# A change to a kernel

A Trainium2 kernel in raw Bass. Each change is traced through the code before it is run; then its result is given, and at the end why.

## The inputs

From the reference program:

~~~python
kernel_name = 'mk_prb_d1_jaxref_r4_57c1df'
_drawn_inputs = setup_inputs
def setup_inputs(seed: int=0):
    np.random.seed(seed)
    _w = jnp.asarray
    def _L0_attn_setup():
        import jax, jax.numpy as jnp
        import numpy as np
        HEADS = 16
        DIM_HEAD = 64
        B, T, C = (4, 512, 256)
        def apply_rope(x):
            d = x.shape[-1]
            seq_len = x.shape[1]
            inv_freq = 1.0 / 10000.0 ** (jnp.arange(0, d, 2, dtype=jnp.float32) / d)
            pos = jnp.arange(seq_len, dtype=jnp.float32)
            ang = pos[:, None] * inv_freq[None, :]
            sin = jnp.sin(ang)[None]
            cos = jnp.cos(ang)[None]
            x1, x2 = (x[..., 0::2], x[..., 1::2])
            rot = jnp.stack([x1 * cos - x2 * sin, x1 * sin + x2 * cos], axis=-1)
            return rot.reshape(x.shape)
        key = jax.random.key(seed)
        ks = jax.random.split(key, 6)
        inner = HEADS * DIM_HEAD
        w = 0.02
        return {'x': jax.random.normal(ks[0], (B, T, C), dtype=jnp.float32), 'Wq': jax.random.normal(ks[1], (C, inner), dtype=jnp.float32) * w, 'Wk': jax.random.normal(ks[2], (C, inner), dtype=jnp.float32) * w, 'Wv': jax.random.normal(ks[3], (C, inner), dtype=jnp.float32) * w, 'Wo': jax.random.normal(ks[4], (inner, C), dtype=jnp.float32) * w, 'bo': jnp.zeros((C,), dtype=jnp.float32)}
    _L0_attn_in = _L0_attn_setup()
    def _L0_ffn_setup():
        import jax, jax.numpy as jnp
        import numpy as np
        B, S, D, E, H, K = (64, 512, 256, 32, 1024, 8)
        key = jax.random.key(seed)
        k0, k1, k2, k3 = jax.random.split(key, 4)
        x = jax.random.normal(k0, (B, S, D), jnp.float32)
        gate_w = jax.random.normal(k1, (E, D), jnp.float32) * (1.0 / np.sqrt(D))
        gate_b = jnp.zeros((E,), jnp.float32)
        w1 = jax.random.normal(k2, (E, D + 1, H), jnp.float32) * (1.0 / np.sqrt(D + 1))
        w2 = jax.random.normal(k3, (E, H + 1, D), jnp.float32) * (1.0 / np.sqrt(H + 1))
        return {'x': x, 'gate_w': gate_w, 'gate_b': gate_b, 'w1': w1, 'w2': w2}
    _L0_ffn_in = _L0_ffn_setup()
    _d = {'L0_attn_x': _L0_attn_in['x'], 'L0_attn_Wq': _L0_attn_in['Wq'], 'L0_attn_Wk': _L0_attn_in['Wk'], 'L0_attn_Wv': _L0_attn_in['Wv'], 'L0_attn_Wo': _L0_attn_in['Wo'], 'L0_attn_bo': _L0_attn_in['bo'], 'L0_ffn_gate_w': _L0_ffn_in['gate_w'], 'L0_ffn_gate_b': _L0_ffn_in['gate_b'], 'L0_ffn_w1': _L0_ffn_in['w1'], 'L0_ffn_w2': _L0_ffn_in['w2']}
    _x0 = _d['L0_attn_x']
    _d['L0_attn_x'] = jax.random.normal(jax.random.fold_in(jax.random.key(seed), 1), (4, 1024, 256), dtype=_x0.dtype)
    del _x0
    return _d
def setup_inputs(seed=0):
    import zlib
    import numpy as np
    out = dict(_drawn_inputs(seed))
    spreads = {'L0_attn_bo': (0.0, 0.1), 'L0_ffn_gate_b': (0.0, 0.1)}
    factors = {'L0_attn_Wq': 8.0, 'L0_attn_Wk': 8.0, 'L0_attn_Wv': 3.311, 'L0_attn_Wo': 3.303}
    for name, (base, spread) in spreads.items():
        noise = np.random.default_rng([zlib.crc32(name.encode()), seed]).standard_normal(out[name].shape)
        drawn = base * np.exp(spread * noise) if base else spread * noise
        out[name] = jnp.asarray(drawn.astype(out[name].dtype))
    for name, factor in factors.items():
        out[name] = (out[name] * factor).astype(out[name].dtype)
    return out
~~~

## The kernel

This version passes the check below. Parts that the changes do not touch are left out, as marked.

~~~python
from contextlib import ExitStack
import concourse.bass as bass
from concourse import mybir
F32 = mybir.dt.float32
F32R = mybir.dt.float32r
BF16 = mybir.dt.bfloat16
ALU = mybir.AluOpType
ACT = mybir.ActivationFunctionType
AX_X = mybir.AxisListType.X
B, T, C = 4, 1024, 256
HEADS, DH = 16, 64
INNER = HEADS * DH
E, TOPK, HID = 32, 8, 1024
P128 = 128
NT = T // P128
KT = C // P128
PAIRS = HEADS // 2
BANK = 512
N = B * PAIRS
SCALE = DH ** -0.5
EPS = 1e-5
MASKED = -1.0e30
USED = -3.0e38
Q4 = HID // 4
GE = 4
# ... lines 26 to 28 left out
    pool.affine_select(out=ap, in_=ap, compare_op=ALU.not_equal, fill=1.0, base=0,
                       pattern=[[-1, ap.shape[-1]]], channel_multiplier=1).then_inc(sem, 1)
GROUPS = 6
MOE = 6
STAT = 10
CHUNKS = [(0, j) for j in range(4)] + [(1, j) for j in range(NT)]
def fill_of(P, g):
    if g in (2, 3):
        unit, half = ((P + 1) // 2, 0) if P % 2 else (P // 2, 1)
        return ("v", unit, 4 * half + 2 * (g - 2)) if 0 <= unit < N // 2 else None
    kind, pair, c = {0: ("q", P + 1, 1), 1: ("k", P + 1, 1), 4: ("k", P + 2, 0), 5: ("q", P + 2, 0)}[g]
    return (kind, pair, c) if 0 <= pair < N else None
# ... lines 41 to 55 left out
        P, g = 0, g - 4
# ... lines 57 to 62 left out
def slots_of(P, g):
# ... lines 64 to 71 left out
    return [s for s in slots if s[0] != "layer1" or g > 2 and s[1] < E // GE]
def outputs_of(P, g):
    y, p = divmod(P, PAIRS)
    if MOE + E // GE <= P <= MOE + E // GE + 1:
# ... lines 76 to 92 stand in the diff
def normalise_of(P, g):
    if g == 0 and 0 < P <= N:
        return 2 * (P - 1) + 1
    return 2 * P if g == 2 and 0 <= P < N else None
STAGES = [(-1, 4), (-1, 5)] + [(P, g) for P in range(N + 1) for g in range(GROUPS)]
FIRST_FILLS = [("k", 0, 0), ("q", 0, 0), ("v", 0, 0), ("q", 0, 1), ("k", 0, 1), ("v", 0, 2)]
FIRST_MAXIMA = maxima_of(-1, 2)[1] + maxima_of(-1, 3)[1]
FILL = {f: n for n, f in enumerate(FIRST_FILLS + [fill_of(P, g) for P, g in STAGES if fill_of(P, g)])}
# ... lines 101 to 121 left out
def attend_block(nc, x, wq, wk, wv, wo, bo, gate_w, gate_b, w1, w2, rot_cos, rot_sin, out):
    PTS = 4
# ... lines 124 to 135 left out
    with ExitStack() as ctx:
        def sb(name, shape, dt=F32):
            return ctx.enter_context(nc.sbuf_tensor(name, shape, dt))
        def ps(name, shape):
            return ctx.enter_context(nc.psum_tensor(name, shape, F32))
        def sem(name):
            return ctx.enter_context(nc.semaphore(name))
        with nc.sbuf_tensor("t_w1t", [P128, 2, KT, HID], F32) as w1t, nc.sbuf_tensor("t_w2t", [P128, 2, 4, 2, C], F32) as w2t:
            pass
        with nc.sbuf_tensor("t_xn", [P128, B, NT, C], F32) as xn:
# ... lines 146 to 149 left out
        woh = sb("t_woh", [P128, 2, PAIRS, C], F32R)
        oh = sb("t_oh", [P128, 2, PAIRS, P128], F32R)
        ol = sb("t_ol", [P128, 2, PAIRS, P128], F32R)
        with nc.sbuf_tensor("t_wsp", [P128, T], F32) as wsp, nc.sbuf_tensor("t_oe", [P128, C], F32) as oe, \
                nc.sbuf_tensor("t_xin", [P128, 2, C], F32) as xin, nc.sbuf_tensor("t_xb", [P128, 2, C], F32) as xb, \
                nc.sbuf_tensor("t_yt", [P128, 2, C], F32) as yt:
# ... lines 156 to 158 left out
        with ExitStack() as first:
# ... lines 160 to 177 left out
            nmax = early(first, "t_nmax", [P128, 1])
# ... lines 179 to 182 left out
        with nc.sbuf_tensor("t_WT", [P128, NT, P128], F32) as WT:
            pass
        part = sb("t_part", [P128, GE, C])
        with nc.sbuf_tensor("t_L", [P128, T], F32) as L:
            pass
# ... lines 188 to 193 stand in the diff
        wraw = sb("t_wraw", [P128, KT, 2 * P128])
# ... lines 195 to 197 left out
        HI = sb("t_HI", [P128, 2, 2, T], F32R)
# ... lines 199 to 203 left out
        D = sb("t_D", [P128, 2, 4, P128], F32R)
        PT = sb("t_PT", [P128, PTS, 2, BANK])
# ... lines 206 to 210 left out
        with nc.sbuf_tensor("t_gT", [P128, B, KT, P128], F32) as gT, nc.sbuf_tensor("t_gw", [E, C], F32) as gw, \
                nc.sbuf_tensor("t_one", [P128, P128], F32) as one, nc.sbuf_tensor("t_pad", [P128, BANK + P128], F32), \
                nc.sbuf_tensor("t_gThl", [P128, 2, B, KT, P128], F32R) as gThl, \
                nc.sbuf_tensor("t_xs", [P128, 2, 2, KT, BANK], F32R) as xs:
            pass
        with nc.sbuf_tensor("t_pad2", [P128, 4, T], F32), nc.sbuf_tensor("t_Lr", [P128, T], F32) as Lr, \
                nc.sbuf_tensor("t_taken", [P128, T], F32) as taken, nc.sbuf_tensor("t_Ex", [P128, T], F32) as Ex, \
                nc.sbuf_tensor("t_Wt", [P128, T], F32) as Wt:
            pass
        OT = sb("t_OT", [P128, PAIRS, T])
        mgT = sb("t_mgT", [P128, KT, B, E + GE])
        bob = sb("t_bob", [P128, C])
# ... lines 223 to 234 stand in the diff
        def raw_of(r):
# ... lines 236 to 249 left out
        proj_done = sem("t_proj_done")
# ... lines 251 to 279 left out
        o_done = sem("t_o_done")
        zeroed = sem("t_zeroed")
        x0_loaded = [sem(f"t_x0_loaded{c}") for c in range(2)]
        xb_loaded = [sem(f"t_xb_loaded{b}") for b in range(1, B)]
# ... lines 284 to 292 left out
        mask_made = sem("t_mask_made")
# ... lines 294 to 296 left out
        g_copied = sem("t_g_copied")
        g_hi = sem("t_g_hi")
# ... lines 299 to 314 left out
        os_loaded = [sem(f"t_os_loaded{i}") for i in range(4)]
# ... lines 316 to 324 left out
        wo_loaded = sem("t_wo_loaded")
        wo_hi = sem("t_wo_hi")
        wo_lo = sem("t_wo_lo")
        oh_done = sem("t_oh_done")
        ol_done = sem("t_ol_done")
        moe_loaded = sem("t_moe_loaded")
        x_loaded = [sem(f"t_x_loaded{i}") for i in range(2)]
# ... lines 332 to 341 stand in the diff
        def unit_bank(u):
            return (pC, pB)[u][:, 1, :]
        def units_before(s):
            return sum(t in UNITS_AT for t in STAGES[:s])
# ... lines 346 to 356 left out
        def out_bank(t):
            return (pC, pB)[t % 2][:, 1, 0:C]
# ... lines 359 to 370 left out
        def _(sp):
# ... lines 372 to 389 left out
            def load_x(y, t):
                sp.dma_start(xin[:, t % 2, :], x[y, t * P128:(t + 1) * P128, :]).then_inc(x_loaded[t % 2], 16)
# ... lines 392 to 413 left out
            def store_recip(n):
                sp.wait_ge(recip_done, n + 1)
                sp.dma_start(r_s[n % 2].rearrange("(p e) -> p e", p=P128), rcomp[:, n % 2, :]).then_inc(recip_stored, 16)
# ... lines 417 to 436 left out
            def start_output(y):
                if y == 0:
                    sp.wait_ge(slot_done, len(SLOT))
                    sp.wait_ge(part_stored, E // GE * 64)
                    sp.wait_ge(wsp_stored, 16)
                else:
                    sp.wait_ge(y_mm, y * NT)
                for j in range(4):
                    sp.dma_start(wsp[j * E:(j + 1) * E, :], wsp_s[y, :, :]).then_inc(moe_loaded, 16)
                sp.dma_start(oe[:, :], o_s[y, :, :, :].rearrange("j e c -> (j e) c")).then_inc(moe_loaded, 16)
                for t in range(2):
                    if y > 0:
                        sp.wait_ge(xb_done, y * NT - 1 + t)
                    load_x(y, t)
# ... lines 451 to 483 left out
            after_weights(("qk", 1))
            sp.wait_ge(zeroed, 2)
            load_b1(0)
            for s, (P, g) in enumerate(STAGES):
# ... lines 488 to 496 stand in the diff
                    sp.wait_ge(raw_done, r + 1)
                    if r >= EARLY + 2:
# ... lines 499 to 507 stand in the diff
                w = weights_of(*STAGES[s - 1]) if s else None
# ... lines 509 to 517 left out
                if g == 0 and P % 2 and PAIRS // 2 <= unit < N // 2:
                    sp.wait_ge(wv_stored, PAIRS // 2 * 16)
                    sp.wait_ge(proj_done, FILL["v", unit - 1, 6] + 1)
                    sp.dma_start(wvs[:, :, :, :].bitcast(F32), wv_s[unit % (PAIRS // 2)]).then_inc(wv_loaded, 16)
                if (P, g) == (MOE - 1, 1):
                    sp.wait_ge(zeroed, 3)
# ... lines 524 to 531 stand in the diff
                    sp.dma_start(o0_s[n // 2, :, n % 2 * BANK:(n % 2 + 1) * BANK],
                                 OT[:, ot_slot(n // 2), n % 2 * BANK:(n % 2 + 1) * BANK]).then_inc(o0_stored, 16)
                if s and STAGES[s - 1] in UNITS_AT:
                    u = UNITS_AT[STAGES[s - 1]]
# ... lines 536 to 542 left out
                        sp.dma_start(wsp_s.rearrange("b e t -> (b e) t"), Wt[:, :]).then_inc(wsp_stored, 16)
                if (P, g) == (MOE + E // GE - 1, 1):
                    sp.wait_ge(slot_done, SLOT["layer1", E // GE - 1, GE - 1] + 1)
                    sp.dma_start(wot[:, :, :], wo.rearrange("(k p) n -> p k n", p=P128)).then_inc(wo_loaded, 16)
                if (P, g) == (N - PAIRS + 1, 3):
                    sp.wait_ge(y_mm, (B - 1) * NT)
                    sp.dma_start(wot[:, :, :], wo.rearrange("(k p) n -> p k n", p=P128)).then_inc(wo_loaded, 16)
                for t in tiles_ahead(P, g):
                    if t >= 4:
                        sp.wait_ge(y_mm, t - 3)
                    if t == 0:
# ... lines 554 to 567 stand in the diff
                r = ROPE[f]
# ... lines 569 to 575 left out
            def accumulate(P, c, j):
# ... lines 577 to 583 left out
                if j == 1:
# ... lines 585 to 591 left out
                    pool.tensor_tensor(a[:, :, off:], first[:, :, off:], pt, ALU.add).then_inc(acc_done, 1)
                else:
                    pool.wait_ge(acc_done, ACC_OPS[P, c, j - 1])
                    pool.tensor_tensor(a[:, :, off:], a[:, :, off:], pt, ALU.add).then_inc(acc_done, 1)
# ... lines 596 to 621 stand in the diff
            pool.tensor_copy(onesr[:, :], one[:, :]).then_inc(const_made, 1)
            pool.memset(nm[:, :], 0.0).then_inc(const_made, 1)
            pool.memset(mgT[:, :, :, E:], 0.0).then_inc(const_made, 1)
# ... lines 625 to 631 left out
            for s, (P, g) in enumerate(STAGES):
# ... lines 633 to 635 left out
                f = fill_of(*STAGES[s - 1]) if s else None
                if f in ROPE:
                    rope(f)
# ... lines 639 to 645 stand in the diff
                n = chunk_index(P, c, j)
                bank = (pA, pB)[n % 2]
                w = chunk_span(c, j)[1]
                act.wait_ge(s_done, n + 1)
                if n < PTS:
                    for r in range(2 * (n % 2), 2 * (n % 2) + 2):
                        if n < 2:
                            act.wait_ge(first_swapped[r], 32)
                        else:
                            act.wait_ge(first_turned[r], 1)
                else:
                    m = n - PTS
                    act.wait_ge(pv_done, m + 1)
                    P0, (c0, j0) = m // len(CHUNKS), CHUNKS[m % len(CHUNKS)]
                    act.wait_ge(acc_done, ACC_OPS[P0, c0, j0 if j0 else 1])
                act.activation(PT[:, n % PTS, :, 0:w], bank[:, :, 0:w], ACT.Exp, scale=SCALE).then_inc(exp_done, 1)
# ... lines 662 to 681 left out
            def high(f):
                kind, P, c = f
                r = ROPE[f]
                z = 0 if kind == "q" else 1
                turned(act, r)
                if P >= 2:
                    act.wait_ge(s_done, chunk_index(P - 2, c, 7 if c else 3) + 1)
                act.activation(HI[:, P % 2, z, c * BANK:(c + 1) * BANK], rot_of(r), ACT.Copy).then_inc(hi_done, 1)
# ... lines 690 to 704 left out
            def load_w1(e):
                act.dma_start(w1t[:, e % 2, :, :], w1[e, 0:C, :].rearrange("(k p) n -> p k n", p=P128)).then_inc(w1_loaded[e % 2], 16)
# ... lines 707 to 709 left out
            def round_out(y, t):
                n = (y - 1) * NT + t
# ... lines 712 to 717 stand in the diff
                act.activation(sd[:, b, c], ve[:, b, c], ACT.Sqrt).then_inc(sqrt_done[n], 1)
            def normalise(b, c, tiles):
                act.wait_ge(stat_done[b + 1 if b else c], STAT)
                for t in tiles:
                    act.activation(xn[:, b, t, :], xn[:, b, t, :], ACT.Identity, bias=nbias[:, b, t:t + 1],
                                   scale=rstd[:, b, t:t + 1]).then_inc(xn_done, 1)
# ... lines 724 to 748 left out
            def weights_high(w):
                if WEIGHTS[w] < 3:
                    act.wait_ge(first_loaded[WEIGHTS[w]], 32)
                else:
                    act.wait_ge(w_loaded, (WEIGHTS[w] - 2) * 32)
                if w[1]:
                    act.wait_ge(wqk_stored if w[0] == "qk" else wv_stored, w[1] * 16)
                    act.wait_ge(proj_done, FILL[("k", w[1] - 1, 1) if w[0] == "qk" else ("v", w[1] - 1, 6)] + 1)
                act.activation((wqk if w[0] == "qk" else wvs)[:, 0, :, :], weights_raw(w), ACT.Copy).then_inc(w_hi, 1)
# ... lines 758 to 781 left out
            high(("k", 0, 0))
            high(("q", 0, 0))
# ... lines 784 to 796 stand in the diff
                if after_gelu:
                    exp(*chunks[0])
                if normalise_of(P, g) is not None:
# ... lines 800 to 806 stand in the diff
                    if kind != "turn" and e + 2 < E:
                        act.wait_ge(slot_done, SLOT[kind, G, k] + 1)
                        (load_w1 if kind == "layer1" else load_w2)(e + 2)
                if (P, g) == (MOE - 1, 2):
# ... lines 811 to 825 left out
                if P % PAIRS == PAIRS - 2 and 0 < b < B:
                    if g == 0:
                        for u in range(2):
                            act.wait_ge(xs_stored[u], (B - 1) * 16)
                        act.wait_ge(proj_done, FILL["q", P + 1, 0] + 1)
                        load_xt(b, 0)
                    if g == 4:
                        act.wait_ge(proj_done, FILL["v", P // 2, 6] + 1)
                        load_xt(b, 1)
                w = weights_of(P, g)
                if w:
# ... lines 837 to 843 stand in the diff
                    b, c = NORM_AT[P, g]
                    normalise(b, c, range(4 * c, 4 * c + 4))
                if (P, g) == (4, 4):
                    act.wait_ge(route_done, 3)
                    act.activation(Ex[:, :], L[:, :], ACT.Exp, bias=nmax[:, :], accum_out=total[:, :]).then_inc(ex_done, 1)
                if (P, g) == (MOE + E // GE + 1, 3):
                    act.wait_ge(wo_loaded, 16)
                    act.activation(woh[:, 0, :, :], wot[:, :, :], ACT.Copy).then_inc(wo_hi, 1)
# ... lines 852 to 857 stand in the diff
                dve.wait_ge(comp_loaded, (n + 1) * 16)
                dve.reciprocal(rcomp[:, n % 2, :], comp[:, n % 2, :]).then_inc(recip_done, 1)
            def normalise(n):
                P, c = n // 2, n % 2
                o = OT[:, ot_slot(P), c * BANK:(c + 1) * BANK]
                dve.wait_ge(recip_loaded, (n + 1) * 32)
                dve.wait_ge(oc_done, n + 1)
                dve.tensor_tensor(o, o, OC[:, n % 2, :], ALU.mult).then_inc(o_done, 1)
            def maximum(pair, m, bank, pieces):
                dve.wait_ge(m_done, m + 1)
                at = 0
# ... lines 869 to 919 left out
            def rest(y, t):
                n = (y - 1) * NT + t
                dve.wait_ge(oh_done, n + 1)
                if n >= 2:
                    dve.wait_ge(y_mm, NT + n - 1)
                dve.tensor_tensor(ol[:, t % 2, :, :], OT[:, :, t * P128:(t + 1) * P128], oh[:, t % 2, :, :].bitcast(F32),
                                  ALU.subtract).then_inc(ol_done, 1)
            def output(y, t):
                n = y * NT + t
                dve.wait_ge(y_mm, n + 1)
                dve.wait_ge(xb_done, n + 1)
# ... lines 931 to 936 stand in the diff
                done = stat_done[n]
                for t in range(4 * h, 4 * h + 4):
                    st = dve.bn_stats(stats[:, b, t, :], xn[:, b, t, :])
                if n > 1 and h == 0:
                    return
                st.then_inc(done, 1)
                dve.wait_ge(done, 1)
                dve.tensor_tensor(both[:, b, c], stats[:, b, c, 1], stats[:, b, c, 4], ALU.add)
                dve.tensor_tensor(gap[:, b, c], stats[:, b, c, 1], stats[:, b, c, 4], ALU.subtract)
                dve.tensor_tensor(square[:, b, c], stats[:, b, c, 2], stats[:, b, c, 5], ALU.add).then_inc(done, 1)
                dve.wait_ge(done, 2)
                dve.tensor_scalar(mean[:, b, c], both[:, b, c], 0.5, None, ALU.mult)
                dve.tensor_tensor(gap2[:, b, c], gap[:, b, c], gap[:, b, c], ALU.mult)
                dve.tensor_scalar(mse[:, b, c], square[:, b, c], 1.0 / C, EPS, ALU.mult, ALU.add).then_inc(done, 1)
                dve.wait_ge(done, 3)
                dve.scalar_tensor_tensor(ve[:, b, c], gap2[:, b, c], 0.25, mse[:, b, c], ALU.mult, ALU.add).then_inc(done, 1)
# ... lines 953 to 1049 left out
            first_maximum(2)
            shift(0, 0)
# ... lines 1052 to 1064 stand in the diff
                for x_ in slots_of(P, g):
                    if x_[0] == "turn":
                        read_slot(*x_)
                if g == 1 and 0 <= P < N:
# ... lines 1069 to 1072 left out
                if g == 0 and 0 <= P < N:
                    combine(P)
                if g == 4 and 0 < P + 1 < N:
# ... lines 1076 to 1095 stand in the diff
                    moments(MOMENTS_AT[P, g] + 1)
                if (P, g) == (4, 3):
                    choose()
                if (P, g) == (4, 4):
# ... lines 1100 to 1107 stand in the diff
                if (P, g) == (MOE + E // GE + 1, 4):
                    dve.wait_ge(wo_hi, 1)
                    dve.wait_ge(y_mm, NT)
                    dve.tensor_tensor(woh[:, 1, :, :], wot[:, :, :], woh[:, 0, :, :].bitcast(F32), ALU.subtract).then_inc(wo_lo, 1)
# ... lines 1112 to 1117 stand in the diff
            def scores(P, c, j):
                n = chunk_index(P, c, j)
                bank = (pA, pB)[n % 2]
# ... lines 1121 to 1123 left out
                last = ("k", P, 1) if j >= 4 else ("q", P, c)
# ... lines 1125 to 1133 left out
                for h in range(2):
                    d = slice(h * DH, (h + 1) * DH)
                    mm = pe.matmul(bank[:, h, 0:w], onesr[d, :], D[d, c, off // P128:, :].rearrange("p i q -> p (i q)"),
# ... lines 1137 to 1146 stand in the diff
                for i, k0, w in pieces:
                    f = ("q", pair, 0) if i < 4 else ("k", pair, 1) if k0 else ("q", pair, 1)
                    pe.wait_ge(hi_done, ROPE[f] + 1)
                    diag = k0 + w == (i + 1) * P128
                    for h in range(2):
                        d = slice(h * DH, (h + 1) * DH)
                        mm = pe.matmul(bank[:, h, at:at + w], HI[d, pair % 2, 0, i * P128:(i + 1) * P128],
# ... lines 1154 to 1163 stand in the diff
                n = FILL[f]
                bank = fill_bank(f)
                if n >= len(FIRST_FILLS):
                    pe.wait_ge(fill_read, sum(g[0] == "v" for g in list(FILL)[:n]))
                    pe.wait_ge(cos_done, sum(g[0] != "v" for g in list(FILL)[:n]))
# ... lines 1169 to 1234 left out
            def slot(kind, G, k):
# ... lines 1236 to 1250 left out
                else:
                    pe.wait_ge(w2_loaded[k % 2], (G * (GE // 2) + k // 2 + 1) * 16)
                    for c in range(2):
                        for j in range(4):
                            mm = pe.matmul(bank[32 * j:32 * j + 32, :], hT[:, c, 32 * j:32 * j + 32], w2t[:, k % 2, j, c, :],
                                           start=(c == 0), stop=(c == 1))
                mm.then_inc(slot_done, 1)
            def output(y, t):
                n = y * NT + t
                bank = out_bank(t)
                if n >= 2:
                    pe.wait_ge(y_done, n - 1)
                if y in (1, 2):
                    pe.wait_ge(ol_done, (y - 1) * NT + t + 1)
                    pe.wait_ge(wo_lo, 1)
                    a = 0
                    for k in range(PAIRS):
                        for o, hw in ((oh, 0), (oh, 1), (ol, 0)):
# ... lines 1269 to 1284 stand in the diff
                if u[0] == "x":
                    b, c = u[1:]
                    pe.wait_ge(xn_done, 6 + 4 * (NORM[b, c] - 1))
                    for k in range(KT):
                        for i in range(4):
                            mm = pe.transpose(unit_bank(k)[:, i * P128:(i + 1) * P128], xn[:, b, 4 * c + i, k * P128:(k + 1) * P128], ident[:, :])
                        mm.then_inc(unit_done, 1)
                elif u[0] == "logit":
                    b = u[1]
                    pe.wait_ge(g_lo, 1)
                    for c in range(2):
                        a = 0
                        for k in range(KT):
                            for hg, hx in TERMS:
                                src = xs[:, c, hx, k, :] if b else xT[:, c, hx, k, :]
                                mm = pe.matmul(unit_bank(c), gThl[:, hg, b, k, :], src, start=(a == 0), stop=(a == 3 * KT - 1))
# ... lines 1301 to 1344 left out
            for k in range(KT):
                tr = pe.transpose(pC[:, 1, k * E:(k + 1) * E], gw[:, k * P128:(k + 1) * P128], ident[0:E, 0:E])
            tr.then_inc(g_trans, 1)
            first_transposes(1)
            fill(("q", 0, 1))
# ... lines 1350 to 1356 stand in the diff
            first_maximum(2)
            fill(("v", 0, 2))
# ... lines 1359 to 1362 left out
            for s, (P, g) in enumerate(STAGES):
                chunks = chunks_of(P, g)
# ... lines 1365 to 1367 left out
                if chunks:
                    pe.wait_ge(max_done, MAXES[P, g])
# ... lines 1370 to 1379 stand in the diff
                        pe.wait_ge(y_done, outputs_before(s))
                        pe.wait_ge(unit_read[0], units_before(s))
                    elif chunks:
# ... lines 1383 to 1389 stand in the diff
                if g == 1 and 0 <= P < N:
                    turn_maxima(P, 1)
                if g == 4 and 0 < P + 1 < N:
                    turn_maxima(P + 1, 0)
                if banks and (u or slots or outputs_of(P, g) or normalise_of(P, g) is not None):
                    pe.wait_ge(max_done, MAXES[P, g] + 1)
                if u:
                    unit(u)
# ... lines 1398 to 1410 stand in the diff
                if normalise_of(P, g) is not None:
                    sums(normalise_of(P, g))
def build(nc, x, wq, wk, wv, wo, bo, gate_w, gate_b, w1, w2, rot_cos, rot_sin, out):
    attend_block(nc, x, wq, wk, wv, wo, bo, gate_w, gate_b, w1, w2, rot_cos, rot_sin, out)
# ... lines 1415 to 1439 left out
~~~

## The check

Each version is built for the chip and then run in the instruction-level simulator with its race detector on. The run must end, and the outputs must be finite and agree with the reference within bounds. A version can fail by a data race, a semaphore race, a deadlock, NaN or inf, wrong values, a read of memory that it has not written, or a refusal by the build. The simulator fills memory that was never written with NaN and refuses most reads of bytes that still belong to an earlier tile.

## Change 1, to the kernel above

~~~diff
--- before.py
+++ after.py
@@ -76,17 +76,20 @@
         n = (P - MOE - E // GE) * GROUPS + g - 1
         return [(0, n)] if 0 <= n < NT else []
     if P == N:
-        tiles = [(), (0, 1), (2,), (3,), (4, 5), (6, 7)][g]
+        tiles = {2: (0, 1, 2, 3), 3: (4, 5, 6, 7)}.get(g, ())
     else:
         tiles = {0: [(), (0,), (1,), (2,), (3,), (4,)], 1: [(5,), (6,), (7,), (), (), ()]}.get(p, [()] * GROUPS)[g]
     return [(y - 1, t) for t in tiles] if y > 1 else []
+PARTS_AT = {(N - 1, 1): [0], (N - 1, 2): [1], (N - 1, 3): [2], (N - 1, 4): [3], (N - 1, 5): [4], (N, 1): [5], (N, 2): [6, 7]}
+def parts_of(P, g):
+    return PARTS_AT.get((P, g), [])
 UNITS_AT = {(0, 5): ("logit", 0), (1, 3): ("x", 1, 0), (1, 4): ("x", 1, 1), (2, 2): ("logit", 1), (2, 3): ("x", 2, 0),
             (2, 4): ("x", 2, 1), (3, 2): ("logit", 2), (3, 3): ("x", 3, 0), (3, 4): ("x", 3, 1), (4, 2): ("logit", 3),
             (5, 0): ("gates",), (5, 1): ("merge",), (5, 2): ("merged",)}
 UNIT = {u: n for n, u in enumerate(UNITS_AT.values())}
 DOUBLE = {u: n for n, u in enumerate([u for u in UNIT if u[0] in ("x", "logit", "gates")])}
 UNIT_STEP = {u: UNIT[u] + sum(DOUBLE[v] < len(DOUBLE) and UNIT[v] < UNIT[u] for v in DOUBLE) for u in UNIT}
-STATISTICS_AT = {(0, 1): (2, 0), (0, 3): (2, 1), (0, 4): (3, 0), (0, 5): (3, 1)}
+STATISTICS_AT = {(0, 2): [(1, 0)], (0, 3): [(1, 1)], (0, 4): [(2, 0)], (0, 5): [(2, 1), (3, 0)], (1, 0): [(3, 1)]}
 MOMENTS_AT = {(1, 1): 1, (1, 4): 2, (2, 1): 3}
 NORM_AT = {(1, 2): (1, 0), (1, 3): (1, 1), (2, 2): (2, 0), (2, 3): (2, 1), (3, 2): (3, 0), (3, 3): (3, 1)}
 NORM = {h: n for n, h in enumerate([(0, 0), (0, 1)] + list(NORM_AT.values()))}
@@ -188,6 +191,8 @@
         b2 = sb("t_b2", [P128, GE, C])
         mT = sb("t_mT", [P128, GE, KT, 32])
         hT = sb("t_hT", [P128, 2, P128])
+        with nc.sbuf_tensor("t_yp", [P128, NT, C], F32) as yp:
+            pass
         xT = sb("t_xT", [P128, 2, 2, KT, BANK], F32R)
         wqk = sb("t_wqk", [P128, 2, KT, 2 * P128], F32R)
         wvs = sb("t_wvs", [P128, 2, KT, 2 * P128], F32R)
@@ -223,12 +228,15 @@
         cos = sb("t_cos", [P128, T])
         sin = sb("t_sin", [P128, T])
         ident = sb("t_ident", [P128, P128])
-        maskq = sb("t_maskq", [P128, 2, P128], BF16)
-        maskk = sb("t_maskk", [P128, 2, P128], BF16)
+        maskq = sb("t_maskq", [P128, DH], BF16)
+        maskk = sb("t_maskk", [P128, DH + P128], BF16)
+        maskd = sb("t_maskd", [P128, DH + P128], BF16)
         sel = sb("t_sel", [P128, NT])
         nm = sb("t_nm", [P128, P128])
         onesr = sb("t_onesr", [P128, P128], F32R)
         ones = onesr[:, 0:32].bitcast(F32)
+        def shifted(mask, d, r):
+            return mask[d, (1 - r) * DH:(1 - r) * DH + P128]
         def weights_raw(w):
             n = WEIGHTS[w]
             return OC[:, n - 1, :].rearrange("p (k n) -> p k n", k=KT) if n in (1, 2) else wraw[:, :, :]
@@ -332,10 +340,17 @@
         xb_done = sem("t_xb_done")
         y_mm = sem("t_y_mm")
         y_done = sem("t_y_done")
+        y_part = sem("t_y_part")
+        y_kept = sem("t_y_kept")
+        last_stored = sem("t_last_stored")
         y_stored = [sem(f"t_y_stored{i}") for i in range(2)]
         block = ctx.enter_context(nc.Block())
         def next_outputs(s):
             return outputs_of(*STAGES[s + 1]) if s + 1 < len(STAGES) else []
+        def next_parts(s):
+            return parts_of(*STAGES[s + 1]) if s + 1 < len(STAGES) else []
+        def parts_before(s):
+            return sum(len(parts_of(*t)) for t in STAGES[:s])
         def fill_bank(f):
             first = {("q", 0, 0): pO[:, :], ("k", 0, 1): pO[:, :], ("v", 0, 0): pC[:, 0, :]}
             return first[f] if f in first else pF[:, :]
@@ -488,9 +503,6 @@
                 n = normalise_of(*STAGES[s - 1]) if s else None
                 if n is not None:
                     store_sums(n)
-                n2 = normalise_of(*STAGES[s - 2]) if s >= 2 else None
-                if n2 is not None:
-                    store_recip(n2)
                 f = fill_of(P, g)
                 if f in ROPE:
                     r = ROPE[f]
@@ -499,9 +511,11 @@
                         sp.wait_ge(sin_done, r - EARLY - 1)
                     for o in range(2):
                         sp.dma_start(swap[o::2, r % 2, :], raw[1 - o::2, :]).then_inc(swapped[r % 2], 16)
+                n2 = normalise_of(*STAGES[s - 2]) if s >= 2 else None
                 if n is not None:
                     load_sums(n)
                 if n2 is not None:
+                    store_recip(n2)
                     spread_recip(n2)
                 for x_ in slots_of(*STAGES[s - 1]) if s else ():
                     after_slot(*x_)
@@ -524,8 +538,10 @@
                     load_b2(0)
                 if (P, g) == (MOE + E // GE, 0):
                     start_output(0)
-                if P > PAIRS and P % PAIRS == PAIRS - 1 and g == 5:
+                if P > PAIRS and P % PAIRS == PAIRS - 1 and g == 5 and P < N - 1:
                     start_output(P // PAIRS)
+                if (P, g) == (N - 2, 5):
+                    start_output(B - 1)
                 n = normalise_of(*STAGES[s - 4]) if s >= 4 else None
                 if n is not None and n < 2 * PAIRS:
                     sp.wait_ge(o_done, n + 1)
@@ -554,14 +570,24 @@
                         sp.wait_ge(slot_done, len(SLOT))
                         sp.wait_ge(o0_stored, 2 * PAIRS * 16)
                     sp.dma_start(os[:, t % 4, :, :], o0_s[:, :, t * P128:(t + 1) * P128].rearrange("p r t -> r p t")).then_inc(os_loaded[t % 4], 16)
+                for t in parts_of(P, g):
+                    if t + 2 < NT:
+                        sp.wait_ge(xb_done, (B - 1) * NT + t + 1)
+                        load_x(B - 1, t + 2)
                 for y, t in outputs_of(P, g):
                     sp.wait_ge(y_done, y * NT + t + 1)
+                    if y == B - 1:
+                        if t % 2:
+                            sp.dma_start(out[y, (t - 1) * P128:(t + 1) * P128, :].rearrange("(t p) c -> p t c", p=P128),
+                                         yp[:, t - 1:t + 1, :]).then_inc(last_stored, 16)
+                        continue
                     sp.dma_start(out[y, t * P128:(t + 1) * P128, :], yt[:, t % 2, :]).then_inc(y_stored[t % 2], 16)
                     if t + 2 < NT:
                         sp.wait_ge(xb_done, y * NT + t + 1)
                         load_x(y, t + 2)
             for u in range(2):
-                sp.wait_ge(y_stored[u], B * NT // 2 * 16)
+                sp.wait_ge(y_stored[u], (B - 1) * NT // 2 * 16)
+            sp.wait_ge(last_stored, NT // 2 * 16)
         @block.gpsimd
         def _(pool):
             def rope(f):
@@ -596,26 +622,29 @@
             def input_and_bias(y, t):
                 n = y * NT + t
                 pool.wait_ge(x_loaded[t % 2], (n // 2 + 1) * 16)
-                if n >= 2:
+                if y == B - 1 and t >= 2:
+                    pool.wait_ge(y_kept, t - 1)
+                elif n >= 2:
                     pool.wait_ge(y_done, n - 1)
                 pool.tensor_tensor(xb[:, t % 2, :], xin[:, t % 2, :], bob[:, :], ALU.add).then_inc(xb_done, 1)
             build_identity(pool, ident[:, :], ident_made, 0)
             pool.memset(gT[:, :, :, :], 0.0).then_inc(g_zero, 1)
             pool.dma_start(bob[:, :], bo.rearrange("(a n) -> a n", a=1).to_broadcast([P128, C])).then_inc(bo_loaded, 16)
             pool.memset(one[:, :], 1.0).then_inc(const_made, 1)
-            pool.memset(maskq[:, :, :], 0.0).then_inc(mask_made, 1)
-            pool.memset(maskk[:, :, :], 0.0).then_inc(mask_made, 1)
-            pool.wait_ge(mask_made, 2)
+            for mask in (maskq, maskd, maskk):
+                pool.memset(mask[:, :], 0.0).then_inc(mask_made, 1)
             for h in range(2):
                 rows = slice(h * DH, (h + 1) * DH)
-                for r in range(2):
-                    pool.wait_ge(mask_made, 2 + 4 * h + 2 * r)
-                    pool.affine_select(out=maskq[rows, r, :], in_=maskq[rows, r, :], compare_op=ALU.not_equal, fill=1.0,
-                                       base=r * DH, pattern=[[-1, P128]], channel_multiplier=1).then_inc(mask_made, 1)
-                    pool.wait_ge(mask_made, 3 + 4 * h + 2 * r)
-                    pool.affine_select(out=maskk[rows, r, :], in_=maskk[rows, r, :], compare_op=ALU.is_ge, fill=MASKED,
-                                       base=r * DH, pattern=[[-1, P128]], channel_multiplier=1).then_inc(mask_made, 1)
-            pool.wait_ge(mask_made, 10)
+                pool.wait_ge(mask_made, 3 + 3 * h)
+                pool.affine_select(out=maskq[rows, :], in_=maskq[rows, :], compare_op=ALU.not_equal, fill=1.0,
+                                   base=0, pattern=[[-1, DH]], channel_multiplier=1).then_inc(mask_made, 1)
+                pool.wait_ge(mask_made, 4 + 3 * h)
+                pool.affine_select(out=maskd[rows, :], in_=maskd[rows, :], compare_op=ALU.is_ge, fill=MASKED,
+                                   base=-DH, pattern=[[1, DH + P128]], channel_multiplier=-1).then_inc(mask_made, 1)
+                pool.wait_ge(mask_made, 5 + 3 * h)
+                pool.affine_select(out=maskk[rows, :], in_=maskk[rows, :], compare_op=ALU.is_ge, fill=MASKED,
+                                   base=DH, pattern=[[-1, DH + P128]], channel_multiplier=1).then_inc(mask_made, 1)
+            pool.wait_ge(mask_made, 9)
             pool.wait_ge(ident_made, 2)
             pool.tensor_tensor(sel[:, :], ident[:, 0:NT], ident[:, DH:DH + NT], ALU.add).then_inc(const_made, 1)
             pool.wait_ge(const_made, 1)
@@ -639,7 +668,10 @@
                 for chunk in chunks_of(P, g):
                     accumulate(*chunk)
                 for y, t in outputs_of(P, g):
-                    input_and_bias(y, t)
+                    if y < B - 1:
+                        input_and_bias(y, t)
+                for t in parts_of(P, g):
+                    input_and_bias(B - 1, t)
         @block.scalar
         def _(act):
             def exp(P, c, j):
@@ -712,6 +744,12 @@
                 act.wait_ge(o_done, 2 * (y * PAIRS + PAIRS - 1) + t // 4 + 1)
                 act.wait_ge(y_mm, max(NT + n - 1, NT))
                 act.activation(oh[:, t % 2, :, :], OT[:, :, t * P128:(t + 1) * P128], ACT.Copy).then_inc(oh_done, 1)
+            def round_part(t):
+                act.wait_ge(o_done, 2 * (N - 2) + t // 4 + 1)
+                act.wait_ge(y_mm, (B - 1) * NT - 1 + min(t, 1))
+                if t >= 2:
+                    act.wait_ge(y_part, t - 1)
+                act.activation(oh[:, t % 2, 0:PAIRS - 1, :], OT[:, 0:PAIRS - 1, t * P128:(t + 1) * P128], ACT.Copy).then_inc(oh_done, 1)
             def root(n):
                 b, c = (n - 1, slice(0, NT)) if n > 1 else (0, slice(4 * n, 4 * n + 4))
                 act.wait_ge(stat_done[n], 4)
@@ -784,13 +822,16 @@
             evict(("q", 0, 1))
             evict(("k", 0, 1))
             evict(("v", 0, 2))
+            act.activation(nmax[:, :], one[:, 0:1], ACT.Exp)
+            weights_high(("qk", 1))
+            exp(0, 0, 0)
+            high(("q", 0, 1))
+            exp(0, 0, 1)
+            high(("k", 0, 1))
+            act.wait_ge(g_copied, B)
+            act.activation(gThl[:, 0, :, :, :], gT[:, :, :, :], ACT.Copy).then_inc(g_hi, 1)
             for b in range(B):
                 act.dma_start(gb[b * E:(b + 1) * E, :], gate_b.rearrange("(e a) -> e a", a=1)).then_inc(gb_loaded, 16)
-            weights_high(("qk", 1))
-            high(("q", 0, 1))
-            act.wait_ge(g_copied, B)
-            act.activation(gThl[:, 0, :, :, :], gT[:, :, :, :], ACT.Copy).then_inc(g_hi, 1)
-            high(("k", 0, 1))
             for s, (P, g) in enumerate(STAGES):
                 chunks = chunks_of(P, g)
                 after_gelu = g == 2 and 0 <= P - MOE < E // GE
@@ -800,7 +841,7 @@
                     copy_out(normalise_of(P, g))
                 if s and normalise_of(*STAGES[s - 1]) is not None:
                     copy_sums(normalise_of(*STAGES[s - 1]))
-                for chunk in chunks[after_gelu:]:
+                for chunk in chunks[after_gelu:] if s else []:
                     exp(*chunk)
                 for kind, G, k in slots_of(*STAGES[s - 1]) if s else ():
                     e = G * GE + k
@@ -837,7 +878,7 @@
                     weights_high(w)
                 if (P, g) in UNITS_AT:
                     unit(UNITS_AT[P, g])
-                if (P, g) == (1, 0):
+                if (P, g) == (1, 1):
                     for n in range(2, B + 1):
                         root(n)
                 if (P, g) in NORM_AT:
@@ -852,6 +893,8 @@
                 for y, t in next_outputs(s):
                     if y in (1, 2):
                         round_out(y, t)
+                for t in next_parts(s):
+                    round_part(t)
         @block.vector
         def _(dve):
             def invert(n):
@@ -931,6 +974,21 @@
                 if n >= 2:
                     dve.wait_ge(y_stored[t % 2], n // 2 * 16)
                 dve.tensor_tensor(yt[:, t % 2, :], out_bank(t), xb[:, t % 2, :], ALU.add).then_inc(y_done, 1)
+            def rest_of_part(t):
+                dve.wait_ge(oh_done, (B - 2) * NT + t + 1)
+                dve.wait_ge(y_mm, (B - 1) * NT - 1 + min(t, 1))
+                if t >= 2:
+                    dve.wait_ge(y_part, t - 1)
+                dve.tensor_tensor(ol[:, t % 2, 0:PAIRS - 1, :], OT[:, 0:PAIRS - 1, t * P128:(t + 1) * P128],
+                                  oh[:, t % 2, 0:PAIRS - 1, :].bitcast(F32), ALU.subtract).then_inc(ol_done, 1)
+            def keep(t):
+                dve.wait_ge(y_part, t + 1)
+                dve.wait_ge(xb_done, (B - 1) * NT + t + 1)
+                dve.tensor_tensor(yp[:, t, :], out_bank(t), xb[:, t % 2, :], ALU.add).then_inc(y_kept, 1)
+            def finish(t):
+                dve.wait_ge(y_mm, (B - 1) * NT + t + 1)
+                dve.wait_ge(y_kept, NT)
+                dve.tensor_tensor(yp[:, t, :], out_bank(t), yp[:, t, :], ALU.add).then_inc(y_done, 1)
             def statistics(n, h):
                 b = n - 1 if n > 1 else 0
                 c = slice(0, NT) if n > 1 else slice(4 * h, 4 * h + 4)
@@ -1052,13 +1110,8 @@
             first_turn(("q", 0, 1))
             low(("q", 0, 1))
             weights_low(("qk", 1))
-            dve.wait_ge(xb_loaded[0], 32)
-            statistics(2, 0)
             low(("k", 0, 1))
             for s, (P, g) in enumerate(STAGES):
-                n = normalise_of(*STAGES[s - 2]) if s >= 2 else None
-                if n is not None:
-                    invert(n)
                 pair, banks = maxima_of(P, g)
                 for m, pieces in enumerate(banks):
                     maximum(pair, MAXES[P, g] + m, (pC, pA)[m % 2], pieces)
@@ -1076,20 +1129,21 @@
                     shift(P + 1, 0)
                 if fill_of(P, g) in ROPE:
                     rope(fill_of(P, g))
+                n = normalise_of(*STAGES[s - 2]) if s >= 2 else None
+                if n is not None:
+                    invert(n)
                 n = normalise_of(*STAGES[s - 3]) if s >= 3 else None
-                if n is not None:
+                if n is not None and P == N:
                     normalise(n)
                 w = weights_of(P, g)
                 if w:
                     weights_low(w)
                 if (P, g) in UNITS_AT:
                     unit(UNITS_AT[P, g])
-                if (P, g) in STATISTICS_AT:
-                    b, h = STATISTICS_AT[P, g]
+                for b, h in STATISTICS_AT.get((P, g), []):
                     dve.wait_ge(xb_loaded[b - 1], 32)
                     statistics(b + 1, h)
-                if (P, g) == (0, 0):
-                    statistics(2, 1)
+                if (P, g) == (0, 2):
                     dve.wait_ge(g_hi, 1)
                     dve.tensor_tensor(gThl[:, 1, :, :, :], gT[:, :, :, :], gThl[:, 0, :, :, :].bitcast(F32), ALU.subtract).then_inc(g_lo, 1)
                 if (P, g) in MOMENTS_AT:
@@ -1100,8 +1154,13 @@
                     mark()
                 if (P, g) == (4, 5):
                     weigh()
+                for t in parts_of(P, g):
+                    keep(t)
                 for y, t in outputs_of(P, g):
-                    output(y, t)
+                    if y < B - 1:
+                        output(y, t)
+                    else:
+                        finish(t)
                 for x_ in slots_of(P, g):
                     if x_[0] != "turn":
                         read_slot(*x_)
@@ -1112,6 +1171,11 @@
                 for y, t in next_outputs(s):
                     if y in (1, 2):
                         rest(y, t)
+                for t in next_parts(s):
+                    rest_of_part(t)
+                n = normalise_of(*STAGES[s - 3]) if s >= 3 else None
+                if n is not None and P < N:
+                    normalise(n)
         @block.tensor
         def _(pe):
             TERMS = ((0, 0), (0, 1), (1, 0))
@@ -1137,10 +1201,10 @@
                                    start=False, stop=not diag)
                 if diag:
                     for r in range(2):
+                        half = slice(r * DH, (r + 1) * DH)
                         for h in range(2):
                             d = slice(h * DH, (h + 1) * DH)
-                            z = (h + r) % 2
-                            mm = pe.matmul(bank[:, h, 0:P128], maskk[d, r, :], maskq[d, r, :], start=False, stop=(r == 1))
+                            mm = pe.matmul(bank[:, h, half], shifted(maskk, d, r), maskq[d, :], start=False, stop=(r == 1))
                 mm.then_inc(s_done, 1)
             def maximum(pair, m, bank, pieces):
                 at = 0
@@ -1154,10 +1218,10 @@
                                        HI[d, pair % 2, 1, k0:k0 + w], start=True, stop=not diag)
                     if diag:
                         for r in range(2):
+                            half = slice(at + w - P128 + r * DH, at + w - P128 + (r + 1) * DH)
                             for h in range(2):
                                 d = slice(h * DH, (h + 1) * DH)
-                                mm = pe.matmul(bank[:, h, at + w - P128:at + w], maskq[d, r, :], maskk[d, r, :],
-                                               start=False, stop=(r == 1))
+                                mm = pe.matmul(bank[:, h, half], shifted(maskd, d, r), maskq[d, :], start=False, stop=(r == 1))
                     at += w
                 mm.then_inc(m_done, 1)
             def fill(f):
@@ -1269,16 +1333,34 @@
                             pe.matmul(bank, o[:, t % 2, k, :], woh[:, hw, k, :], start=(a == 0), stop=False)
                             a += 1
                 else:
-                    pe.wait_ge(wo_loaded, 32 if y else 16)
-                    if y:
-                        pe.wait_ge(o_done, 2 * (y * PAIRS + PAIRS - 1) + t // 4 + 1)
-                    else:
-                        pe.wait_ge(os_loaded[t % 4], (t // 4 + 1) * 16)
+                    pe.wait_ge(wo_loaded, 16)
+                    pe.wait_ge(os_loaded[t % 4], (t // 4 + 1) * 16)
                     for k in range(PAIRS):
-                        o = OT[:, k, t * P128:(t + 1) * P128] if y else os[:, t % 4, k, :]
-                        pe.matmul(bank, o, wot[:, k, :], start=(k == 0), stop=False)
+                        pe.matmul(bank, os[:, t % 4, k, :], wot[:, k, :], start=(k == 0), stop=False)
                 pe.wait_ge(moe_loaded, (y + 1) * 80)
                 pe.matmul(bank, wsp[:, t * P128:(t + 1) * P128], oe[:, :], start=False, stop=True).then_inc(y_mm, 1)
+            def part(t):
+                bank = out_bank(t)
+                if t >= 2:
+                    pe.wait_ge(y_kept, t - 1)
+                else:
+                    pe.wait_ge(y_done, (B - 1) * NT)
+                pe.wait_ge(ol_done, (B - 2) * NT + t + 1)
+                a = 0
+                for k in range(PAIRS - 1):
+                    for o, hw in ((oh, 0), (oh, 1), (ol, 0)):
+                        pe.matmul(bank, o[:, t % 2, k, :], woh[:, hw, k, :], start=(a == 0), stop=False)
+                        a += 1
+                pe.wait_ge(moe_loaded, B * 80)
+                pe.matmul(bank, wsp[:, t * P128:(t + 1) * P128], oe[:, :], start=False, stop=True).then_inc(y_part, 1)
+            def last(t):
+                pe.wait_ge(y_kept, NT)
+                if t >= 2:
+                    pe.wait_ge(y_done, (B - 1) * NT + t - 1)
+                pe.wait_ge(wo_loaded, 32)
+                pe.wait_ge(o_done, 2 * (N - 1) + t // 4 + 1)
+                pe.matmul(out_bank(t), OT[:, PAIRS - 1, t * P128:(t + 1) * P128], wot[:, PAIRS - 1, :],
+                          start=True, stop=True).then_inc(y_mm, 1)
             def unit(u):
                 pe.wait_ge(unit_read[0], UNIT[u])
                 pe.wait_ge(unit_read[1], sum(UNIT[v] < UNIT[u] for v in DOUBLE))
@@ -1350,7 +1432,7 @@
             pe.wait_ge(fill_read, 1)
             pe.wait_ge(g_copied, B)
             pe.wait_ge(x0_lo, KT)
-            pe.wait_ge(mask_made, 10)
+            pe.wait_ge(mask_made, 9)
             first_maximum(0)
             first_maximum(1)
             fill(("k", 0, 1))
@@ -1370,10 +1452,15 @@
                     scores(*chunks[0])
                     pe.wait_ge(slot_read, sum(len(slots_of(*t)) for t in STAGES[:s]))
                     pe.wait_ge(y_done, outputs_before(s))
+                    pe.wait_ge(y_kept, parts_before(s))
                     pe.wait_ge(d_done, turns_before(s))
                     pe.wait_ge(unit_read[1], doubles_before(s))
                     scores(*chunks[1])
+                after_gelu = g == 2 and 0 <= P - MOE < E // GE
+                first_tile = (P, g) == (MOE + E // GE, 1)
                 for m, pieces in enumerate(banks):
+                    if m == 1 and after_gelu and fill_of(P, g):
+                        fill(fill_of(P, g))
                     if m == 0:
                         pe.wait_ge(sums_read, sum(normalise_of(*t) is not None for t in STAGES[:s]))
                         pe.wait_ge(slot_read, sum(len(slots_of(*t)) for t in STAGES[:s]))
@@ -1383,7 +1470,7 @@
                         pe.wait_ge(exp_done, chunk_index(*chunks[0]) + 1)
                     pe.wait_ge(max_done, max(MAXES[P, g] + m - 1, 0))
                     maximum(pair, MAXES[P, g] + m, (pC, pA)[m % 2], pieces)
-                if fill_of(P, g):
+                if fill_of(P, g) and not after_gelu:
                     fill(fill_of(P, g))
                 if chunks:
                     pe.wait_ge(exp_done, chunk_index(*chunks[1]) + 1)
@@ -1398,13 +1485,20 @@
                 for x_ in slots:
                     if x_[0] == "turn":
                         slot(*x_)
+                for t in parts_of(P, g):
+                    part(t)
                 for y, t in outputs_of(P, g):
-                    output(y, t)
+                    if y == B - 1:
+                        last(t)
+                    elif not first_tile:
+                        output(y, t)
                 for x_ in slots:
                     if x_[0] == "layer1":
                         slot(*x_)
                 for chunk in chunks:
                     values(*chunk)
+                if first_tile:
+                    output(0, 0)
                 for x_ in slots:
                     if x_[0] == "layer2":
                         slot(*x_)
~~~

### Trace

1. The hunks, in order.
 - Schedules: `outputs_of(N, g)` becomes g2 → 0..3 and g3 → 4..7; `PARTS_AT` is new; `STATISTICS_AT` holds lists and is later.
 - Buffers: `yp` (8 KiB, laid over later tensors); `maskq` [128,64], `maskk` and `maskd` [128,192].
 - Semaphores `y_part`, `y_kept`, `last_stored`.
 - SP: `store_recip` after the swap; `start_output(B-1)` at (30,5); paired last stores.
 - Pool: last-batch bias gating; mask building.
 - Act: `round_part`; an Exp into `nmax`; two exps before the loop; `root` at (1,1).
 - DVE: `rest_of_part`, `keep`, `finish`; `invert`, `normalise` and `g_lo` later.
 - PE: half-width mask matmuls, `part`, `last`, an early fill at `after_gelu`, `output(0,0)` later.

2. Space. The masks were 1024 bytes per partition and are now 128+384+384 = 896. `yp` is released at once, so `xT` (2·2·2·512·4 = 16 KiB) starts on its bytes and covers all 8 KiB. No growth.

3. Mask values. `maskk` keeps 64+p−j ≥ 0, so it is masked for j > 64+p. `shifted` takes columns 64..191 for r=0: key k is masked when k > p. For r=1 it takes 0..127: masked when k > 64+p. With `maskq` an identity of 64, out[k, q] is masked exactly when the key exceeds the query.
 `maskd` keeps j−64−p ≥ 0. In `maximum`, out[q, k] is masked for q < k (r=0) and q < 64+k (r=1). Both are right. The two r halves cover 64 columns each, and both h still write separate banks. Operands are bf16 on 64 partitions.

4. Does the first half lack a needed `stop`? It ends with `stop=False`. The Trainium skill (PSUM) says `last_mm` has no observable effect on hardware. The preceding matmul in a diagonal chunk wrote these columns, so the mask accumulates.

5. `mask_made`: three memsets, then three selects per h, total 9. Waits 3,4,5 and 6,7,8, then 9; PE waits 9. Each in-place select follows its memset. No stale 10 is printed.

6. Early exps. Can `exp(0,0,0)` ahead of `high(("q",0,1))` hang? It needs `s_done` 1. `scores(0,0,0)` uses `last = ("q",0,0)`, already high. The first three maxima cover tiles 0..3 (128+256+384+512 = 1280 columns, three banks), which wait on ("q",0,0) only. `shift(0,0)` on DVE precedes `low(("q",0,1))`. Both scores of a stage come before its maxima, so PE does not need ("q",0,1) first. The skip `if s else []` implies stage (-1,4) holds chunks 0 and 1; `chunks_of` is left out.
 PT aliasing: n=0 waits `first_swapped` 0,1 and n=1 waits 2,3, which are explicit, so the lost order after `high` is not needed for the swap sources. `raw_of` and `rot_of` are left out.

7. The Exp into `nmax` reads `one`. Who orders the pool memset before it? PE waits `mask_made` 9, then fills ("k",0,1); act's `evict(("k",0,1))` follows that fill. The memset precedes the mask selects on Pool, where each core handles its own partitions in turn and completion needs all cores. The later DVE write of `nmax` is at stage (4,3), far downstream. Value e, finite.

8. `g_lo` moves from (0,0) to (0,2). `gT` is 4 KiB and starts OT's bytes. Act's `copy_out(0)` is also at (0,2), since `normalise_of(0,2)` = 0. Could it write `gT` while DVE reads it? That depends on what `copy_out` writes and on its waits, both left out. The consumer `logit 0` at (0,5) waits `g_lo`, so the product itself is ordered. This remains an open possibility, not a finding.

9. Statistics: the six entries cover (1..3, 0..1); each waits `xb_loaded[b-1]`. The last, (3,1), is at (1,0); `root` at (1,1) waits 4; `moments` follow at (1,1), (1,4), (2,1). `NORM_AT` starts at (1,2).

10. `invert` now follows `rope` in DVE's stage s. SP issues the swap before `store_recip(n2)`, which waits `recip_done` from stage s. The move of `store_recip` keeps that wait from holding back the swap. `comp_loaded` comes from SP stage s−1.
 `normalise` at the end of stage s+3: SP's store waits at s+4. For y=1, n=31 belongs to (16,0), is normalised at (16,3), and `round_out` of tile 4 runs at (16,4). Closed.

11. Parts, first trip. At (31,0) `round_part(0)` waits `o_done` 61 (n=60, pair 30 c0) and `y_mm` 23, which is `output(2,6)`, the last reader of oh slot 0; t=1 waits 24. DVE writes `ol`, count 17. At (31,1) `part(0)` waits `y_done` 24, `ol_done` 17 and `moe_loaded` 320 = 4·80. `keep(0)` waits `y_part` 1 and `xb_done` 25. `start_output(3)` at (30,5) supplied x tiles 0 and 1 (`x_loaded` 13·16).
 Middle, t=4: rounded at (31,4), `o_done` 62; n=61 is normalised at the end of (31,3). `y_part` 3 frees the oh slot. x tile 4 was requested by part 2's `load_x`.
 Last, t=7: rounded at (32,1) with `y_part` 6 = part 5, issued in that stage. x tile 7 is loaded when `xb_done` reaches 30, after part 5. Pool waits `y_kept` 6.

12. PSUM for parts: t even uses pC[:,1], odd pB[:,1]. The next scores into pB wait `y_kept >= parts_before(s)`. Pair maxima feeding P+1 do not exist at P=31, and `combine(31)` at (31,0) ends pair 31's maxima, so the missing `parts_of` in the `if banks and` guard costs nothing there. `part(t)` waits `y_kept` t−1, freeing its own bank.

13. `yp` over `xT`: the last fill is unit 15, half 1, at (30,3). `keep(0)` waits a PE matmul issued after it, and PE completes matmuls in order. The last `load_xt` is at P=22. Each `yp[:, t]` is written by `keep` before `finish` reads it.

14. `last(0)` waits `y_kept` 8, `wo_loaded` 32 (second load at (25,3)) and `o_done` 63 (n=62, normalised at (31,5)). `last(4)` waits 64: n=63 is inverted at (32,2) before the `keep` calls, and SP spreads it before blocking on `y_done`; `normalise(63)` at (32,3) precedes `finish(4)`. `last(2)` waits `y_done` 25, from `finish(0)`. `finish` reads one PSUM and one SBUF input, legal on VectorE.
 Sum: x + bo + pairs 0..6 + MoE, then pair 7: complete. Final waits: 3·4·16 = 192 per `y_stored`, 4·16 = 64 on `last_stored`. Both match.

15. The early `fill` at `after_gelu` runs only if `banks` has a second entry, or that fill is lost and `proj_done` stalls. The three first maxima split over (-1,2) and (-1,3), so g=2 holds one or two; `maxima_of` is left out, and the guard `m == 1` fits two. `output(0,0)` after `values` at (14,1): act's exps do not need it, and DVE's wait on `y_mm` 1 is met later in the same stage.

16. Weighing: no printed line gives a failure. The riskiest new access is `yp` over `xT`, closed by `dve.wait_ge(y_part, t + 1)`. The remaining doubts are a race on `gT` at (0,2) and the bank count at g=2, both on left-out lines. A pass is forecast.

Verdict before the run: it passes the check (chance of passing: 72 in 100).

### Result

The version read memory that it had not written, or went out of bounds.

~~~text
RuntimeError: Attempt to read data for sbuf tensor t_woh (id: 12) accessed memory that's potentially conflicting with
  - t_wo (line 150, 
~~~

## Trying a fix

The message names a read of `t_woh` that meets bytes of a tensor `t_wo...` made at line 150; the text is cut there. Three added lines put that at left-out line 147 of the first version, so it is likely `wot`, likely laid over `woh[:, 1]`: `wo_lo` waits `y_mm` 8 before writing there, and the second load waits `y_mm` 24. At (25,3) SP reloads all eight pairs into `wot`. Formerly batch 3 read only `wot`. Change 1 added `part`, which from (31,1) reads `woh[:, hw, k, :]` for k 0 to 6 with `hw` 1, now raw weights. A repair must keep those low halves until `part(7)`, while `last` needs raw pair 7 only. Loading just that pair leaves the bytes of k 0 to 6 alone; reloading later would wait on every part. No other printed line reads `wot` afterwards.

~~~diff
--- before.py
+++ after.py
@@ -563,5 +563,5 @@
                 if (P, g) == (N - PAIRS + 1, 3):
                     sp.wait_ge(y_mm, (B - 1) * NT)
-                    sp.dma_start(wot[:, :, :], wo.rearrange("(k p) n -> p k n", p=P128)).then_inc(wo_loaded, 16)
+                    sp.dma_start(wot[:, PAIRS - 1, :], wo[(PAIRS - 1) * P128:PAIRS * P128, :]).then_inc(wo_loaded, 16)
                 for t in tiles_ahead(P, g):
                     if t >= 4:
~~~

The load writes only 1 KiB per partition, the pair 7 slice that `last` reads and `part` skips. `y_mm` 24 still holds it behind batch 2's last reader of that slice, and the increment stays 16, so `wo_loaded` 32 is still reached. The fix needs `wot` to line up pair for pair with `woh[:, 1]`, as the in-place subtraction suggests. A fault that this one hid in `part`, `last` or `yp` could still show, since the run stopped before their results were compared. Chance of passing: 84 in 100.

The patched version passed the check.

The pass confirms that the full reload into `wot` was the fault, and that the pair 7 slice touches nothing `part` reads; it does not show which half of `woh` was hit, and the patched version was not run on a chip. The patch cures the fault: the load keeps its place at (25,3) and its count, and nothing of the change is given up. The layout that the try took from left-out lines remains an inference.

## Why change 1 failed

The deciding rule comes from the check's statement: most reads of bytes that still belong to another tile are refused, and here the reload had made bytes of `woh` belong to `wot`. Before the change, `sp.wait_ge(y_mm, (B - 1) * NT)` protected the reads of `woh`, because only batches 1 and 2 read `woh`, and 24 outputs covered them all.

A chip would be harmed too: the DMA really overwrites those bytes. If the low half is hit, `oh` is multiplied by high plus full weights, nearly doubling the projection of pairs 0 to 6 (not run).

The trace in hindsight. Step 14 lists its waits correctly, but its sum is not complete in value. It cites "`wo_loaded` 32 (second load at (25,3))" as readiness of `wot` and never asks what that DMA overwrites. Step 11 counts `oh`, `ol` and `moe_loaded` for `part(0)` but never asks who last wrote `woh`, whose reads the change extended from batch 2 to the parts at (31,1) to (32,2).

The printed lines pointed there. A second load of the same `wo` into `wot` suggests that something had destroyed it; `dve.wait_ge(y_mm, NT)` before writing `woh[:, 1]` guards the readers of `wot`; the wait before the reload guards the readers of `woh`. Together they indicate shared bytes.

Step 16 therefore named the wrong riskiest access, left this one out of its remaining doubts, and forecast a pass. The doubts of steps 8 and 15 are not shown as faults: the patched version changes neither place and passes.

To carry over. When a change gives an existing buffer a later reader, find every write after its old last read, including a reload of a differently named tensor. A wait on the old readers' count before such a reload can be a sign of shared bytes.
